# A change to a kernel

A Trainium2 kernel in raw Bass. Each change is traced through the code before it is run; then its result is given, and at the end why.

## The inputs

From the reference program:

~~~python
kernel_name = 'mk_gnn_preln_d2_gnn_r8_fe1c5e'
~~~

The reference program's inputs, by name, type and shape:

~~~text
x: float32 [6250, 128]
src: int32 [206250]
dst: int32 [206250]
edge_attr_128: float32 [206250, 128]
L0_gnn_W: float32 [128, 128]
L0_gnn_b: float32 [128]
L0_gnn_gamma: float32 [128]
L0_gnn_beta: float32 [128]
L1_gnn_u: float32 [64, 128]
L1_gnn_W1: float32 [384, 128]
L1_gnn_b1: float32 [128]
L1_gnn_W2: float32 [128, 128]
L1_gnn_b2: float32 [128]
L1_gnn_W3: float32 [128, 128]
L1_gnn_b3: float32 [128]
~~~

## The kernel

This version passes the check below. Parts that the changes do not touch are left out, as marked.

~~~python
# ... lines 1 to 3 stand in the diff
F32 = mybir.dt.float32
F32R = mybir.dt.float32r
BF16 = mybir.dt.bfloat16
F16 = mybir.dt.float16
I32 = mybir.dt.int32
I16 = mybir.dt.int16
ALU = mybir.AluOpType
ACT = mybir.ActivationFunctionType
AX = mybir.AxisListType
P = 128
GT = 5
GE = GT * P
CG = 4
CT = CG * GT
W = 32
WT = 6
CP = CT * WT
WC = 96
R = 3
QUAD = 4
EPS = 1e-5
NOWHERE = 20000.0
DB = 9
def gnn_kernel(nc, x, src, dst, edge_attr, w_gcn, b_gcn, gamma, beta, u, w1, b1, w2, b2, w3, b3, out):
    N, D = x.shape
    E = src.shape[0]
    NC = 512
    BC = NC // P
    NB = -(-N // P)
# ... lines 33 to 35 left out
    S = -(-E // (R * CT * P))
    STEPS = S + 1
    GLESS = (0, 1, 15)
    GN = STEPS - len(GLESS)
    GB = S * CG
    CC = R * S
    FULL = E // GE
    AW = N + WC
    KEYS = NB * WT
    DN = 2 * STEPS
# ... lines 46 to 56 left out
    with ExitStack() as ctx:
        def sb(name, shape, dt=F32, scope=ctx):
            return scope.enter_context(nc.sbuf_tensor(name, shape, dt))
        def bank(name, shape, scope):
# ... lines 61 to 65 left out
            def link(ins):
                count[0] += 1
                ins.then_inc(steps, 1)
                v.wait_ge(steps, count[0])
            return link
        dinv = sb("dinv", [P, NB])
        acc = sb("acc", [P, 2, AW])
# ... lines 73 to 81 left out
        dense_now = sb("dense_now", [CP, DN])
# ... lines 83 to 85 left out
        span_int = sb("span_int", [1, 2], I32)
        iota_c = sb("iota_c", [P, WC])
        iota_w = sb("iota_w", [P, W])
        ident = sb("ident", [P, P])
# ... lines 90 to 95 stand in the diff
            v.tensor_tensor(shift[:], m0, m1, ALU.subtract)
            link(v.tensor_tensor(rstd[:], s0, s1, ALU.add))
            v.tensor_scalar(mean[:], mean[:], 0.5, None, ALU.mult)
            link(v.scalar_tensor_tensor(out=shift[:], in0=shift[:], scalar=0.25, in1=shift[:],
                                        op0=ALU.mult, op1=ALU.mult))
            v.scalar_tensor_tensor(out=var[:], in0=rstd[:], scalar=1.0 / P, in1=shift[:],
                                   op0=ALU.mult, op1=ALU.add).then_inc(var_ready, 1)
# ... lines 103 to 106 left out
            v.scalar_tensor_tensor(out=shift[:], in0=mean[:], scalar=-1.0, in1=rstd[:],
                                   op0=ALU.mult, op1=ALU.mult).then_inc(norm_ready, 1)
        iota_key = sb("iota_key", [P, KEYS, 2], F16)
        iota_lo = iota_key[:, 0:P, :]
# ... lines 111 to 116 stand in the diff
        HOTS = 4
        drel_last = sb("drel_last", [P, GB, GT], I16, degree)
        iota_deg = sb("iota_deg", [P, WT, CT], I16, degree)
        iota_node = sb("iota_node", [CP, P, S], F16, degree)
# ... lines 121 to 126 left out
        hot = [sb(f"deg_hot{k}", [P, DB, WT, CT], BF16, degree) for k in range(HOTS)]
        low_hot = [sb(f"low_hot{k}", [CP, P, S], F16, degree) for k in range(R)]
        block_hot = sb("block_hot", [CP, R, NB, S], F16, degree)
        hot_ready, counted, low_made, placed_deg, deg_step = (
            sem(f"deg_{n}", degree) for n in "hot counted low_made placed step".split())
# ... lines 132 to 155 left out
        def weigh_blocks(v, r):
            whole = [CP, NB, S]
            v.tensor_tensor(block_hot[:, r], block_hot[:, r], tally[:, r * S:(r + 1) * S].unsqueeze(1)
                            .to_broadcast(whole), ALU.mult).then_inc(low_made, 1)
# ... lines 160 to 178 left out
        with ExitStack() as scope:
# ... lines 180 to 233 left out
            with nc.Block() as block:
# ... lines 235 to 329 left out
                def _(v):
# ... lines 331 to 399 left out
                    for k, first in enumerate(GLESS):
                        last = (GLESS + (STEPS,))[k + 1]
# ... lines 402 to 417 left out
                    v.scalar_tensor_tensor(out=dense_node[:, 2 * S:DN], in0=ps_x[0:CP, 3 * CC + 2 * S:3 * CC + DN],
                                           scalar=-float(WT), in1=start_all[0:CP, 1, GN:S],
                                           op0=ALU.add, op1=ALU.subtract)
                    low_nodes(v, link)
# ... lines 422 to 427 stand in the diff
                    make_low(v, 1)
                    make_hot(v, 5)
# ... lines 430 to 448 left out
                def _(act):
                    def save_turn(k):
                        act.wait_ge(turned, k + 1)
                        first = 0
                        rows = turn[k % 2] if k < 2 * R else ps_rows_t
                        if R <= k < 2 * R:
                            act.copy(rel[:, k - R], rows[:, 0:GT, 0:GB]).then_inc(turn_read, 1)
# ... lines 456 to 461 left out
                        else:
# ... lines 463 to 465 left out
                            part = slice(c * GB * GT, min((c + 1) * GB, DN * CG) * GT)
# ... lines 467 to 496 left out
                def _(pe):
                    def turn_rows(k):
# ... lines 499 to 502 left out
                        if k < R:
                            rows, by_edge = drow[:, k, :], False
                        elif k < 2 * R:
                            rows, by_edge = grow[:, k - R, :], True
                        elif k == 2 * R:
                            rows, by_edge = raw_d[:, 1, :].bitcast(F32), True
# ... lines 509 to 529 left out
                    def find_slots():
# ... lines 531 to 543 left out
                        for k in range(R):
                            first, last = (0, S) if k < 2 else (GN, S)
# ... lines 546 to 590 left out
        with ExitStack() as scope:
            ps_tally = bank("ps_tally", [P, 512], scope)
            ps_degree = bank("ps_degree", [P, 512], scope)
            with nc.If(passes > 1):
                with nc.Fori(1, passes):
                    with nc.Block() as block:
                        @block.vector
                        def _(v):
# ... lines 599 to 602 left out
                    with nc.Block() as block:
                        @block.vector
                        def _(v):
# ... lines 606 to 615 left out
                            v.tensor_tensor(dinv[:], dinv[:], ps_degree[:, 0:NB], ALU.add)
                        @block.tensor
                        def _(pe):
                            for b in range(BATCHES):
# ... lines 620 to 626 stand in the diff
            scaled = sb("scaled", [P, ROWS, NC], scope=scope)
            ps_rows = [bank(f"ps_rows{k}", [P, BC, P], scope) for k in range(ROWS)]
            ps_self = [bank(f"ps_self{k}", [P, NC], scope) for k in range(2)]
# ... lines 630 to 634 left out
            with nc.Block() as block:
                @block.gpsimd
                def _(pool):
                    pool.wait_ge(affine, 1)
                    for c in range(CHUNKS):
# ... lines 640 to 642 left out
                        pool.tensor_scalar(scaled[:, c % ROWS, 0:n], h_t[:, c * NC:c * NC + n], bn[:, 4:5], bn[:, 6:7],
                                           ALU.mult, ALU.add).then_inc(scaled_ok, 1)
                    pool.memset(acc[:, 0, NB * P:], 0.0)
                @block.tensor
                def _(pe):
# ... lines 648 to 666 left out
                def _(act):
                    act.activation(dinv[:], dinv[:], ACT.Sqrt, bias=1.0).then_inc(deg_root, 1)
                    def save_self(c):
                        n = width(c) * P
                        act.wait_ge(self_turned, c + 1)
                        act.copy(h_t[:, c * NC:c * NC + n], ps_self[c % 2][:, 0:n]).then_inc(self_saved, 1)
# ... lines 673 to 681 left out
                def _(v):
# ... lines 683 to 687 left out
                    v.tensor_tensor(bn[:, 6:7], BETA, bn[:, 5:6], ALU.subtract).then_inc(affine, 1)
                    v.wait_ge(deg_root, 1)
                    v.reciprocal(dinv[:], dinv[:]).then_inc(dinv_ok, 1)
                    v.wait_ge(dinv_ok, 1)
                    def low_part(c):
# ... lines 693 to 699 stand in the diff
                        if c >= ROWS:
                            v.wait_ge(row_out[c % ROWS], 16 * (c // ROWS))
# ... lines 702 to 711 left out
                def _(sp):
# ... lines 713 to 719 left out
        ATTRS = 8
        GATHERS = GT
# ... lines 722 to 728 stand in the diff
        FEWER_SUMS = {p: [(what, t) for what, t in pieces if what < 2] for p, pieces in SUMS.items()}
        def gathers(s):
            return 0 <= s < STEPS and s not in GLESS
        def gathered_before(s):
            return sum(gathers(k) for k in range(s))
        def chunk_of(s, j):
            if j == 2:
                return 1, gathered_before(s)
# ... lines 737 to 770 stand in the diff
            gather_in = [sem(f"gather_in{k}", scope) for k in range(GATHERS)]
            rows_saved = sem("rows_saved", scope)
            last_in = sem("last_in", scope)
            with nc.Fori(0, passes):
                with nc.Block() as block:
                    @block.vector
                    def _(v):
                        v.sem_clear(pass_step)
# ... lines 779 to 792 left out
                with nc.Fori(0, chunk_passes):
                    with nc.Block() as block:
                        @block.sync
                        def _(sp):
                            for s in (summed, rows_used, last_in, *attr_in):
# ... lines 798 to 804 stand in the diff
                            pool.dma_reset()
                            for s in (attr_hots, rows_hots, sums_saved, rows_saved, place_hots, placed, added, *gather_in):
                                pool.sem_clear(s)
                        @block.vector
                        def _(v):
                            v.sem_clear(pass_step)
# ... lines 811 to 815 left out
                    with nc.Block() as block:
                        @block.sync
                        def _(sp):
                            for a in range(CC):
                                r, c = chunk_of(*ATTR[a])
                                if a >= 2:
                                    sp.wait_ge(summed, a - 1)
# ... lines 823 to 825 left out
                                for g in range(groups, CG):
                                    sp.dma_start(attr[:, held + g, :], attr_last).then_inc(last_in, 16)
# ... lines 828 to 833 left out
                        def _(pool):
                            for s in range(GN):
                                for t in range(GT):
# ... lines 837 to 839 left out
                                    for g in range(CG):
                                        pool.indirect_dma_start(
                                            gathered[:, n % GATHERS, g, :], None, table,
                                            bass.IndirectOffsetOnAxis(ap=index[:, s * CG + g, t:t + 1], axis=0),
# ... lines 844 to 864 stand in the diff
                                    act.wait_ge(placed, attr_place(a - 1) + 1)
                                act.copy(sums_sb[:, 1, :], ps_sums[:, 1, 0:P]).then_inc(sums_saved, 1)
                            def save_rows(s):
                                k = gathered_before(s)
                                act.wait_ge(rows_used, GT * (k + 1))
                                if k >= 1:
                                    before = max(t for t in range(s) if gathers(t))
                                    act.wait_ge(placed, PLACE_NO["rows", before] + 1)
# ... lines 873 to 897 stand in the diff
                                if n >= 2:
                                    v.wait_ge(built, QUAD * (n - 1))
                                d, b = divmod(n, QUADS)
                                first = column_of(d) * CT + b * QUAD
# ... lines 902 to 908 left out
                                v.tensor_tensor(key_hot[:, n % 2],
# ... lines 910 to 912 left out
                                 .then_inc(hots, 1)
# ... lines 914 to 919 left out
                            def make_attr_hot(s, j):
                                if s + j >= 1:
                                    v.wait_ge(summed, ATTR_NO[s - 1 + j, 1 - j] + 1)
                                make_hot(attr_hot, *chunk_of(s, j)).then_inc(attr_hots, 1)
                            def make_rows_hot(s):
                                k = gathered_before(s)
                                if k >= 1:
                                    before = max(t for t in range(s) if gathers(t))
                                    v.wait_ge(summed, ATTR_NO[before, 2] + 1)
                                    v.wait_ge(rows_used, GT * k)
                                make_hot(rows_hot, 1, k).then_inc(rows_hots, 1)
                            def make_place(n, nodes):
                                if n >= 2:
                                    v.wait_ge(placed, n - 1)
# ... lines 934 to 946 stand in the diff
                            def add(what, s, r, first, last):
                                n = PLACE_NO[what, s]
# ... lines 949 to 961 stand in the diff
                                for b in range(2 * QUADS):
# ... lines 963 to 1019 stand in the diff
                                        pe.wait_ge(rows_hots, k + 1)
                                    else:
                                        pe.wait_ge(attr_hots, s * 2 + j + 1)
                                    if not (first and j == 0):
                                        pe.wait_ge(sums_saved, a)
                                    pe.wait_ge(attr_in[held], loads)
                                hot = rows_hot if j == 2 else attr_hot
# ... lines 1027 to 1030 left out
                                if t == GT - 1:
                                    ins.then_inc(summed, 1)
                            def sum_rows(k, t, first):
# ... lines 1034 to 1037 left out
                                pe.wait_ge(gather_in[t], k * (16 * CG) + 16 * CG)
                                for g in range(CG):
# ... lines 1040 to 1091 stand in the diff
                                            loads = i * 48 - (like + odd) * 24 + 16 * (a_like // 2 + 1)
# ... lines 1093 to 1110 stand in the diff
                                last = s
                                while gathers(s - 1) and gathers(s) and s % 2 and last + 2 <= STEPS\
                                        and gathers(last) and gathers(last + 1):
                                    last += 2
                                if last > s + 2:
                                    with pe.Fori((s + 1) // 2, (last + 1) // 2) as i:
                                        step(i, 1, s)
                                        step(i, 0, s + 1)
                                    s = last
# ... lines 1120 to 1135 stand in the diff
            xs = sb("xs2", [P, NB, P], scope=scope)
            stats = sb("stats2", [P, NB, 6], scope=scope)
            mean, var, rstd, shift = (sb(n, [P, NB], scope=scope) for n in ("mean2", "var2", "rstd2", "shift2"))
            w1_sb = sb("w1_sb", [P, 3, P], scope=scope)
            w2_sb, w3_sb = (sb(n, [P, P], scope=scope) for n in ("w2_sb", "w3_sb"))
            w_in, b1u_done = sem("mlp_w_in", scope), sem("mlp_b1u_done", scope)
            relu_ring, h2_ring, h2t_ring, z1_ring, z2_ring, y_ring = (
                ring(n) for n in ("relu_ring", "h2_ring", "h2t_ring", "z1_ring", "z2_ring", "y_ring"))
            ps_turn, ps_1, ps_2, ps_3 = ([bank(f"ps_{n}{k}", [P, NC], scope) for k in range(2)]
# ... lines 1145 to 1161 left out
            with nc.Block() as block:
                @block.sync
                def _(sp):
                    sp.dma_start(w1_sb[:], w1.rearrange("(k p) n -> p k n", p=P)).then_inc(w_in, 16)
                    sp.dma_start(w2_sb[:], w2).then_inc(w_in, 16)
                    sp.dma_start(w3_sb[:], w3).then_inc(w_in, 16)
# ... lines 1168 to 1171 left out
                    sp.dma_start(xs[0:TAILN, FB, :], x[FB * P:N, :]).then_inc(x_in[CHUNKS - 1], 16)
                    sp.dma_start(b3_rows[:], b3.rearrange("(a n) -> a n", a=1).to_broadcast([P, P]))\
                      .then_inc(b3_in, 16)
                    for c in range(CHUNKS):
                        sp.wait_ge(y_ready, c + 1)
                        rows_of = y_ring[:, c % 2, :].rearrange("p (b f) -> p b f", b=BC)
                        if c < CHUNKS - 1:
                            sp.dma_start(out_full[:, c * BC:(c + 1) * BC, :], rows_of).then_inc(y_out[c % 2], 16)
                        else:
                            sp.dma_start(out[FB * P:N, :], rows_of[0:TAILN, 0, :]).then_inc(y_out[c % 2], 16)
# ... lines 1182 to 1184 left out
                def _(pool):
# ... lines 1186 to 1197 left out
                def _(v):
                    link = chained(v, dve_step)
                    def add_conv(c):
                        v.wait_ge(x_in[c], 16)
                        v.wait_ge(relu_ready, c + 1)
                        for b in range(c * BC, c * BC + width(c)):
                            part = slice((b - c * BC) * P, (b - c * BC + 1) * P)
# ... lines 1205 to 1241 left out
                def _(act):
                    for c in range(CHUNKS):
# ... lines 1244 to 1250 left out
                        act.copy(acc[:, 1, c * NC:c * NC + n], ps_2[c % 2][:, 0:n]).then_inc(agg_saved, 1)
# ... lines 1252 to 1278 left out
                def _(pe):
                    for c in range(CHUNKS):
                        if c >= 2:
# ... lines 1282 to 1289 stand in the diff
                            pe.matmul(ps_3[0][:, 0:1], w1_sb[:, 2, :], U, start=True, stop=True).then_inc(b1u_done, 1)
                        n = width(c) * P
# ... lines 1292 to 1297 left out
                    for s in range(CHUNKS + M3_AT):
                        if s < CHUNKS:
# ... lines 1300 to 1302 left out
                            for k in range(width(s)):
                                part = slice(k * P, (k + 1) * P)
# ... lines 1305 to 1321 left out
                        if s >= M3_AT:
# ... lines 1323 to 1326 left out
                            for k in range(width(c)):
                                part = slice(k * P, (k + 1) * P)
# ... lines 1329 to 1352 left out
~~~

## The check

Each version is built for the chip and then run in the instruction-level simulator with its race detector on. The run must end, and the outputs must be finite and agree with the reference within bounds. A version can fail by a data race, a semaphore race, a deadlock, NaN or inf, wrong values, a read of memory that it has not written, or a refusal by the build. The simulator fills memory that was never written with NaN and refuses most reads of bytes that still belong to an earlier tile. The race detector takes semaphore waits and drains, with what follows from them, as order. Queue order serves between TensorE's matmuls and transposes, except in the row-tile case below; on another engine it does not order a compute instruction's write after an earlier compute instruction's read, whatever the distance. It also counts as data races, when nothing orders them, two engines on one PSUM bank and 32-partition quadrant, reads included; two matmuls from different row tiles of one tiling mode into one bank and quadrant; and two Pool instructions in which different Q7 cores both read or both write the same 16 partitions, the cores being counted from each operand's start partition. A wait on an engine's compute instruction covers its earlier compute instructions. Most reads of SBUF or PSUM bytes last written under another tensor's name are refused, padding included.

## Change 1, to the kernel above

~~~diff
--- before.py
+++ after.py
@@ -1,3 +1,4 @@
+import math
 from contextlib import ExitStack
 import concourse.bass as bass
 from concourse import mybir
@@ -90,6 +91,8 @@
         cols = sb("cols", [P, 8])
         B_GCN, GAMMA, BETA, B1, B2, U, b1u, eps_col = (cols[:, k:k + 1] for k in range(8))
         bn = sb("bn", [P, 8])
+        size = sb("size", [P, 3])
+        unscale = sb("unscale", [P, P])
         def layer_norm_stats(v, link, stats, mean, var, rstd, shift, var_ready, root_ready, norm_ready, meanwhile=None):
             m0, m1, s0, s1 = stats[:, :, 1], stats[:, :, 4], stats[:, :, 2], stats[:, :, 5]
             v.tensor_tensor(mean[:], m0, m1, ALU.add)
@@ -111,6 +114,18 @@
         BLOCKS = (0, 2, 1)
         def flat(tile):
             return tile[:].rearrange("p g t -> p (g t)")
+        def find_scale(v, link):
+            v.scalar_tensor_tensor(out=size[:, 0:1], in0=GAMMA, scalar=-1.0, in1=GAMMA, op0=ALU.mult, op1=ALU.max)
+            link(v.scalar_tensor_tensor(out=size[:, 1:2], in0=BETA, scalar=-1.0, in1=BETA, op0=ALU.mult, op1=ALU.max))
+            link(v.scalar_tensor_tensor(out=size[:, 0:1], in0=size[:, 0:1], scalar=math.sqrt(N) * 1.01,
+                                        in1=size[:, 1:2], op0=ALU.mult, op1=ALU.add))
+            link(v.tensor_scalar(size[:, 0:1], size[:, 0:1], 1e-25, None, ALU.max))
+            link(v.tensor_single_scalar(size[:, 0:1].bitcast(I32), size[:, 0:1].bitcast(I32), 0x7f800000, ALU.bitwise_and))
+            link(v.tensor_scalar(size[:, 1:2], size[:, 0:1], 2.0 ** -14, None, ALU.mult))
+            link(v.reciprocal(size[:, 2:3], size[:, 1:2]))
+            v.tensor_tensor(GAMMA, GAMMA, size[:, 2:3], ALU.mult)
+            v.tensor_tensor(BETA, BETA, size[:, 2:3], ALU.mult)
+            v.tensor_scalar(unscale[:], ident[:], size[:, 1:2], None, ALU.mult)
         h_t = acc[:, 0, 0:NB * P]
         xs = acc[:, 1, 0:NB * P].rearrange("p (b f) -> p b f", f=P)
         degree = ExitStack()
@@ -422,6 +437,8 @@
                     def bn_part(c):
                         v.wait_ge(lin_saved, c + 1)
                         return v.bn_stats(bstats[:, c, :], h_t[:, c * NC:min(N, (c + 1) * NC)])
+                    v.wait_ge(w_in, 16 * W_LOADS)
+                    find_scale(v, link)
                     make_low(v, 0)
                     make_hot(v, 4)
                     bn_part(0)
@@ -620,7 +637,7 @@
                                 count(pe, b, ps_tally)
                             place_degrees(pe, ps_degree)
         degree.close()
-        table_sb = sb("table_sb", [P, NB, 2, P], F32R)
+        table_sb = sb("table_sb", [P, NB, 2, P], F16)
         ROWS = 3
         with ExitStack() as scope:
             row_ring = sb("row_ring", [P, ROWS, BC, P], scope=scope)
@@ -693,7 +710,7 @@
                         n = width(c)
                         v.wait_ge(high_ready, c + 1)
                         v.tensor_tensor(table_sb[:, c * BC:c * BC + n, 1, :], row_ring[:, c % ROWS, 0:n, :],
-                                        table_sb[:, c * BC:c * BC + n, 0, :].bitcast(F32), ALU.subtract)\
+                                        table_sb[:, c * BC:c * BC + n, 0, :], ALU.subtract)\
                          .then_inc(low_ready, 1)
                     for c in range(CHUNKS):
                         n = width(c)
@@ -722,7 +739,10 @@
         QUADS = CT // QUAD
         PAIRS = CT // 2
         LAG = 2
-        PART = [range(NB * j // CT, NB * (j + 1) // CT) for j in range(CT)]
+        SLOTS = 2 * CP
+        TILES = 2 * CT
+        WIN = 2 * P
+        PART = [range(2 * NB * j // TILES, 2 * NB * (j + 1) // TILES) for j in range(TILES)]
         SUMS = {1: [(0, 0), (0, 1)], 3: [(0, 2), (0, 3)], 5: [(0, 4), (3, 0)], 7: [(3, 1)], 8: [(1, 0), (1, 1)],
                 10: [(1, 2), (1, 3)], 12: [(1, 4), (3, 2)], 14: [(2, 0), (2, 1)], 16: [(2, 2), (2, 3)],
                 18: [(2, 4), (3, 3)], 19: [(3, 4)]}
@@ -737,34 +757,33 @@
             return (2 * j, s) if s < S else (1, GN + j)
         ATTR = [(s, j) for s in range(STEPS) for j in range(3 if gathers(s) else 2)]
         ATTR_NO = {what: a for a, what in enumerate(ATTR)}
-        PLACES = [(what, t) for s in range(STEPS + 1) for what, t in (
-                      ("rows", s - 1), ("dense0", s - 1), ("attr0", s), ("attr1", s), ("dense1", s - 1))
+        PLACES = [(what, t) for s in range(STEPS + 2) for what, t in (
+                      ("rows", s - 1), ("dense0", s - 2), ("attr0", s), ("attr1", s), ("dense1", s - 2))
                   if 0 <= t < STEPS and (what != "rows" or gathers(t))]
         PLACE_NO = {what: n for n, what in enumerate(PLACES)}
-        def place_bank(n):
-            what, s = PLACES[n]
-            return int(what == "attr1" or what == "dense1" and s < STEPS - 1)
+        def place_bank(what, s):
+            return (s + (what == "rows")) % 2
         def attr_place(a):
             s, j = ATTR[a]
             return PLACE_NO["rows" if j == 2 else f"attr{j}", s]
         with ExitStack() as scope:
-            counts_sb = [sb(f"counts_sb{k}", [P, NB, CP], F32R, scope) for k in range(2)]
+            counts_sb = [sb(f"counts_sb{k}", [P, NB, SLOTS], F16, scope) for k in range(2)]
             lo_hot = sb("lo_hot", [P, 2, 2, P, 2], BF16, scope)
             key_hot = sb("key_hot", [P, 2, 2, KEYS, 2], BF16, scope)
             attr_hot = sb("attr_hot", [P, GT, CG, W], scope=scope)
             rows_hot = sb("rows_hot", [P, GT, CG, W], scope=scope)
             place_hot = sb("place_hot", [P, 2, WC], scope=scope)
-            product = sb("product", [CP, P], scope=scope)
-            product_low = sb("product_low", [CP, P], scope=scope)
+            product_t = sb("product_t", [P, SLOTS], scope=scope)
+            product = sb("product", [CP, 2, P], scope=scope)
             sums_sb = sb("sums_sb", [P, 2, P], scope=scope)
             attr = sb("attr", [P, ATTRS, GE], scope=scope)
             gathered = sb("gathered", [P, GATHERS, CG, P], scope=scope)
             ps_counts = [bank(f"ps_counts{k}", [P, 2, 512], scope) for k in range(2)]
             ps_product = [bank(f"ps_product{k}", [P, 512], scope) for k in range(2)]
             ps_sums = bank("ps_sums", [P, 2, 512], scope)
-            (pass_step, hots, built, saved, multiplied, low_saved, product_ready, attr_hots, summed, sums_saved, place_hots,
+            (pass_step, hots, built, saved, multiplied, product_saved, product_turned, product_ready, attr_hots, summed, sums_saved, place_hots,
              placed, added) = (sem(n, scope) for n in (
-                "pass_step", "hots", "built", "saved", "multiplied", "low_saved", "product_ready", "attr_hots", "summed",
+                "pass_step", "hots", "built", "saved", "multiplied", "product_saved", "product_turned", "product_ready", "attr_hots", "summed",
                 "sums_saved", "place_hots", "placed", "added"))
             rows_used, rows_hots = sem("rows_used", scope), sem("rows_hots", scope)
             attr_in = [sem(f"attr_in{k}", scope) for k in range(2)]
@@ -798,7 +817,7 @@
                                 sp.sem_clear(s)
                         @block.scalar
                         def _(act):
-                            for s in (hots, built, saved, multiplied, low_saved, product_ready):
+                            for s in (hots, built, saved, multiplied, product_saved, product_turned, product_ready):
                                 act.sem_clear(s)
                         @block.gpsimd
                         def _(pool):
@@ -844,21 +863,20 @@
                                         ).then_inc(gather_in[n % GATHERS], 16)
                         @block.scalar
                         def _(act):
-                            def save_pair(d, k):
-                                n = d * PAIRS + k
+                            def save_pair(s, k):
+                                n = s * 2 * PAIRS + k
                                 act.wait_ge(built, 2 * n + 2)
-                                if k == 0 and d >= 2:
-                                    act.wait_ge(multiplied, d - 1)
-                                act.copy(counts_sb[d % 2][:, :, 2 * k * WT:(2 * k + 2) * WT]
+                                if k == 0 and s >= 2:
+                                    act.wait_ge(multiplied, s - 1)
+                                act.copy(counts_sb[s % 2][:, :, 2 * k * WT:(2 * k + 2) * WT]
                                          .rearrange("p h (t n) -> p t h n", n=WT),
                                          ps_counts[n % 2][:, :, 0:KEYS].rearrange("p t (h n) -> p t h n", n=WT))\
                                    .then_inc(saved, 1)
-                            def save_low(d):
-                                act.wait_ge(multiplied, d + 1)
-                                if d >= 1:
-                                    act.wait_ge(product_ready, d)
-                                act.copy(product_low[:], ps_product[d % 2][0:CP, P:2 * P])\
-                                   .then_inc(low_saved, 1)
+                            def save_product(s):
+                                act.wait_ge(multiplied, s + 1)
+                                if s >= 1:
+                                    act.wait_ge(product_turned, s)
+                                act.copy(product_t[:], ps_product[s % 2][:, 0:SLOTS]).then_inc(product_saved, 1)
                             def save_sums(a):
                                 act.wait_ge(summed, a + 1)
                                 if a >= 1:
@@ -873,25 +891,24 @@
                                 act.copy(sums_sb[:, 0, :], ps_sums[:, 0, 0:P]).then_inc(rows_saved, 1)
                             for s in range(STEPS):
                                 for p in range(2 * PAIRS):
-                                    save_pair(2 * s + p // PAIRS, p % PAIRS)
-                                    if p == 0 and s >= 1:
-                                        save_low(2 * s - 2)
+                                    save_pair(s, p)
+                                    if p == 0:
+                                        if s >= 2:
+                                            save_product(s - 2)
                                         if gathers(s - 1):
                                             save_rows(s - 1)
                                     if p == 6:
                                         save_sums(ATTR_NO[s, 0])
-                                    if p == 10 and s >= 1:
-                                        save_low(2 * s - 1)
                                     if p == 13:
                                         save_sums(ATTR_NO[s, 1])
                                     if p == 19 and gathers(s):
                                         save_sums(ATTR_NO[s, 2])
                             save_rows(STEPS - 1)
-                            save_low(DN - 2)
-                            save_low(DN - 1)
+                            save_product(STEPS - 2)
+                            save_product(STEPS - 1)
                         @block.vector
                         def _(v):
-                            regs = [[v.alloc_register(f"start{k}_{j}") for j in range(R)] for k in range(2)]
+                            regs = [[v.alloc_register(f"start{k}_{j}") for j in range(R)] for k in range(3)]
                             def column_of(d):
                                 return d % 2 * S + d // 2 if d < 2 * S else d
                             def make_quad(n):
@@ -934,13 +951,15 @@
                                 rows = nodes.shape[0]
                                 v.tensor_scalar(place_hot[0:rows, n % 2, :], iota_c[0:rows, :], nodes, None,
                                                 ALU.is_equal).then_inc(place_hots, 1)
-                            def join(d):
-                                v.wait_ge(low_saved, d + 1)
-                                if d >= 1:
-                                    v.wait_ge(placed, PLACE_NO[f"dense{(d - 1) % 2}", (d - 1) // 2] + 1)
-                                v.tensor_tensor(product[:], ps_product[d % 2][0:CP, 0:P], product_low[:], ALU.add).then_inc(product_ready, 1)
-                                column = column_of(d)
-                                make_place(PLACE_NO[f"dense{d % 2}", d // 2], dense_now[:, column:column + 1])
+                            def take_product(s):
+                                v.wait_ge(product_turned, s + 1)
+                                if s >= 1:
+                                    v.wait_ge(placed, PLACE_NO["dense1", s - 1] + 1)
+                                v.tensor_copy(product[:], ps_product[s % 2][0:CP, 0:2 * P].rearrange("p (j f) -> p j f", j=2))\
+                                 .then_inc(product_ready, 1)
+                            def make_dense_place(s, j):
+                                column = column_of(2 * s + j)
+                                make_place(PLACE_NO[f"dense{j}", s], dense_now[:, column:column + 1])
                             def make_attr_place(s, j):
                                 r, c = chunk_of(s, j)
                                 make_place(attr_place(ATTR_NO[s, j]), slot_now[:, r, c:c + 1])
@@ -949,13 +968,13 @@
                                 v.wait_ge(placed, n + 1)
                                 if n >= 1:
                                     v.wait_ge(added, n)
-                                start = v.snap(regs[s % 2][r], min_val=0, max_val=N)
+                                start = v.snap(regs[s % 3][r], min_val=0, max_val=N)
                                 win = acc[:, first:last, bass.ds(start, WC)]
-                                new = ps_product[place_bank(n)][:, 2 * P + first * WC:2 * P + last * WC]\
+                                new = ps_product[place_bank(what, s)][:, WIN + first * WC:WIN + last * WC]\
                                     .rearrange("p (a n) -> p a n", n=WC)
                                 v.tensor_tensor(win, win, new, ALU.add).then_inc(added, 1)
                             def load_starts(s):
-                                v.load(regs[s % 2], starts_int[0:1, s, :])
+                                v.load(regs[s % 3], starts_int[0:1, s, :])
                             make_attr_hot(0, 0)
                             for s in range(STEPS):
                                 late = gathers(s - 1)
@@ -963,57 +982,66 @@
                                     make_quad(2 * QUADS * s + b)
                                     if b == 1 and gathers(s):
                                         make_rows_hot(s)
-                                    if b == 2 and s >= 1:
-                                        join(2 * s - 2)
+                                    if b == 2 and s >= 2:
+                                        take_product(s - 2)
+                                        make_dense_place(s - 2, 0)
                                     if b == 3:
                                         if late:
                                             add("rows", s - 1, 1, 0, 2)
                                         make_attr_place(s, 0)
                                     if b == 4:
-                                        if s >= 1:
-                                            add("dense0", s - 1, 0, 0, 1)
+                                        if s >= 2:
+                                            add("dense0", s - 2, 0, 0, 1)
                                         make_attr_hot(s, 1)
                                     if b == 5:
                                         load_starts(s)
                                         add("attr0", s, 0, 1, 2)
                                         make_attr_place(s, 1)
                                     if b == 7:
-                                        if s >= 1:
-                                            join(2 * s - 1)
+                                        if s >= 2:
+                                            make_dense_place(s - 2, 1)
                                         if s < STEPS - 1:
                                             make_attr_hot(s + 1, 0)
                                     if b == 8:
                                         add("attr1", s, 2, 1, 2)
                                     if b == 9:
-                                        if s >= 1:
-                                            add("dense1", s - 1, 2, 0, 1)
+                                        if s >= 2:
+                                            add("dense1", s - 2, 2, 0, 1)
                                         if gathers(s):
                                             make_attr_place(s, 2)
                             s = STEPS - 1
-                            join(DN - 2)
                             add("rows", s, 1, 0, 2)
-                            add("dense0", s, 0, 0, 1)
-                            join(DN - 1)
-                            add("dense1", s, 2, 0, 1)
+                            for t in (s - 1, s):
+                                take_product(t)
+                                make_dense_place(t, 0)
+                                make_dense_place(t, 1)
+                                add("dense0", t, 0, 0, 1)
+                                add("dense1", t, 2, 0, 1)
                         @block.tensor
                         def _(pe):
-                            def build(s, half, q, first):
-                                pair = half * PAIRS + q // 2
+                            def build(s, q, first):
+                                pair = q // 2
                                 if q % 2 == 0 and not (first and pair < 2):
                                     pe.wait_ge(saved, s * (2 * PAIRS) + pair - 1)
-                                n = half * CT + q
                                 if q % QUAD == 0:
-                                    pe.wait_ge(hots, s * (2 * QUADS) + n // QUAD + 1)
-                                b, part, c = n // QUAD % 2, n % QUAD // 2, n % 2
-                                pe.matmul(ps_counts[n // 2 % 2][:, c, 0:KEYS], lo_hot[:, b, part, :, c],
+                                    pe.wait_ge(hots, s * (2 * QUADS) + q // QUAD + 1)
+                                b, part, c = q // QUAD % 2, q % QUAD // 2, q % 2
+                                pe.matmul(ps_counts[pair % 2][:, c, 0:KEYS], lo_hot[:, b, part, :, c],
                                           key_hot[:, b, part, :, c], start=True, stop=True).then_inc(built, 1)
-                            def multiply(half, blocks):
-                                for h in blocks:
-                                    ins = pe.matmul(ps_product[half][0:CP, 0:2 * P], counts_sb[half][:, h, :],
-                                                    table_sb[:, h, :, :].rearrange("p a f -> p (a f)"),
-                                                    start=(h == 0), stop=(h == NB - 1))
-                                if blocks[-1] == NB - 1:
+                            def multiply(side, parts):
+                                for part in parts:
+                                    h, low = divmod(part, 2)
+                                    ins = pe.matmul(ps_product[side][:, 0:SLOTS], table_sb[:, h, low, :],
+                                                    counts_sb[side][:, h, :], start=(part == 0),
+                                                    stop=(part == 2 * NB - 1))
+                                if parts[-1] == 2 * NB - 1:
                                     ins.then_inc(multiplied, 1)
+                            def turn_product(s, side):
+                                pe.wait_ge(product_saved, s + 1)
+                                for j in range(2):
+                                    ins = pe.transpose(ps_product[side][0:CP, j * P:(j + 1) * P],
+                                                       product_t[:, j * CP:(j + 1) * CP], ident[:])
+                                ins.then_inc(product_turned, 1)
                             def sum_attr(s, k, a, held, loads, j, t, first):
                                 if t == 0:
                                     if j == 2:
@@ -1040,52 +1068,51 @@
                                     ins = pe.matmul(ps_sums[g * W:(g + 1) * W, 0, 0:P], rows_hot[:, t, g, :],
                                                     gathered[:, t, g, :], start=(t == 0), stop=(t == GT - 1))
                                 ins.then_inc(rows_used, 1)
-                            def place(what, n, side, first, last=False):
+                            def place(what, n, hot, side, first=False):
                                 pe.wait_ge(place_hots, n + 1)
-                                if not (first and what == "attr0"):
+                                if not first:
                                     pe.wait_ge(added, n)
-                                bank = ps_product[int(what in ("attr1", "dense1") and not last)]
+                                bank = ps_product[side]
                                 if what in ("dense0", "dense1"):
-                                    half = int(what == "dense1")
-                                    ins = pe.matmul(bank[:, 2 * P:2 * P + WC], product[:],
-                                                    place_hot[0:CP, side, :], start=True, stop=True)
+                                    ins = pe.matmul(bank[:, WIN:WIN + WC], product[:, int(what == "dense1"), :],
+                                                    place_hot[0:CP, hot, :], start=True, stop=True)
                                 else:
                                     for k in range(0 if what == "rows" else 1, 2):
-                                        ins = pe.matmul(bank[:, 2 * P + k * WC:2 * P + (k + 1) * WC], sums_sb[:, k, :],
-                                                        place_hot[:, side, :], start=True, stop=True)
+                                        ins = pe.matmul(bank[:, WIN + k * WC:WIN + (k + 1) * WC], sums_sb[:, k, :],
+                                                        place_hot[:, hot, :], start=True, stop=True)
                                 ins.then_inc(placed, 1)
-                            def place_rows(s, k, a, n, side):
+                            def place_rows(s, k, a, n, hot, side):
                                 pe.wait_ge(sums_saved, a)
                                 pe.wait_ge(rows_saved, k)
-                                pe.wait_ge(product_ready, s * 2 - 1)
-                                place("rows", n, side, False)
-                            def place_dense(s, n, side, half):
-                                pe.wait_ge(product_ready, s * 2 - 1 + half)
-                                place(f"dense{half}", n, side, False)
-                            def place_attr(s, a, n, side, j, first):
+                                pe.wait_ge(product_ready, s - 1)
+                                place("rows", n, hot, side)
+                            def place_dense(s, n, hot, side, j):
+                                pe.wait_ge(product_ready, s - 1)
+                                place(f"dense{j}", n, hot, side)
+                            def place_attr(s, a, n, hot, side, j, old):
                                 pe.wait_ge(sums_saved, a + 1)
-                                if not first:
-                                    pe.wait_ge(product_ready, s * 2 - 1 + j)
-                                place(f"attr{j}", n, side, first)
+                                if old:
+                                    pe.wait_ge(product_ready, s - 1)
+                                place(f"attr{j}", n, hot, side, not old and n == 0)
                             def step(i, odd, like):
                                 s, first = i * 2 - odd, like == 0
                                 k = s - like + gathered_before(like)
                                 a0 = s * 3 - like * 3 + ATTR_NO[like, 0]
                                 late = gathers(like - 1)
-                                n_like = PLACE_NO["attr0", like] - (0 if first else 1 + late)
+                                old = like >= 2
+                                n_like = PLACE_NO["attr0", like] - (1 + late if old else 0)
                                 n0 = s * 5 - like * 5 + n_like
+                                side = like % 2
                                 for p in range(2 * PAIRS):
-                                    half, pair = divmod(p, PAIRS)
-                                    for q in (2 * pair, 2 * pair + 1):
-                                        build(s, half, q, first)
-                                        if q == LAG and half == 0 and not first:
+                                    for q in (2 * p, 2 * p + 1):
+                                        build(s, q, first)
+                                        if q == LAG and not first:
                                             pe.wait_ge(saved, s * (2 * PAIRS))
                                             pe.wait_ge(added, n0)
-                                        if q == LAG and half == 1:
-                                            pe.wait_ge(saved, s * (2 * PAIRS) + PAIRS)
-                                            pe.wait_ge(added, 1 if first else n0 + 2 + late)
-                                        if not first or half == 1 and q >= LAG:
-                                            multiply((half + (q >= LAG)) % 2, PART[(q - LAG) % CT])
+                                        if q >= LAG and not first:
+                                            multiply(1 - side, PART[q - LAG])
+                                        if q < LAG and old:
+                                            multiply(side, PART[TILES - LAG + q])
                                     for what, t in (SUMS if gathers(like) else FEWER_SUMS).get(p, ()):
                                         if what < 3:
                                             a_like = ATTR_NO[like, what]
@@ -1093,18 +1120,19 @@
                                             sum_attr(s, k, a0 + what, a_like % 2, loads, what, t, first)
                                         else:
                                             sum_rows(k, t, gathered_before(like) == 0)
+                                    if p == 3 and old:
+                                        turn_product(s - 2, side)
                                     if p == 5 and late:
-                                        place_rows(s, k, a0, n0, n_like % 2)
-                                    if p == 6 and not first:
-                                        place_dense(s, n0 + late, (n_like + late) % 2, 0)
+                                        place_rows(s, k, a0, n0, n_like % 2, side)
+                                    if p == 6 and old:
+                                        place_dense(s, n0 + late, (n_like + late) % 2, side, 0)
+                                    n = 1 + late if old else 0
                                     if p == 8:
-                                        n = 0 if first else 1 + late
-                                        place_attr(s, a0, n0 + n, (n_like + n) % 2, 0, first)
+                                        place_attr(s, a0, n0 + n, (n_like + n) % 2, side, 0, old)
                                     if p == 15:
-                                        n = 1 if first else 2 + late
-                                        place_attr(s, a0 + 1, n0 + n, (n_like + n) % 2, 1, first)
-                                    if p == 16 and not first:
-                                        place_dense(s, n0 + 3 + late, (n_like + 3 + late) % 2, 1)
+                                        place_attr(s, a0 + 1, n0 + n + 1, (n_like + n + 1) % 2, side, 1, old)
+                                    if p == 16 and old:
+                                        place_dense(s, n0 + n + 2, (n_like + n + 2) % 2, side, 1)
                             assert PART[0][0] == 0
                             s = 0
                             while s < STEPS:
@@ -1120,16 +1148,22 @@
                                 else:
                                     step((s + 1) // 2, s % 2, s)
                                     s += 1
+                            s, side, n = STEPS, STEPS % 2, PLACE_NO["rows", STEPS - 1]
                             for q in range(LAG):
-                                multiply(0, PART[CT - LAG + q])
-                            pe.wait_ge(saved, PAIRS * DN)
-                            pe.wait_ge(added, PLACE_NO["dense1", STEPS - 2] + 1)
-                            multiply(1, range(NB))
-                            s, n = STEPS, PLACE_NO["rows", STEPS - 1]
-                            place_rows(s, GN, CC, n, n % 2)
-                            place_dense(s, n + 1, (n + 1) % 2, 0)
-                            pe.wait_ge(product_ready, DN)
-                            place("dense1", n + 2, n % 2, False, last=True)
+                                multiply(side, PART[TILES - LAG + q])
+                            pe.wait_ge(saved, 2 * PAIRS * STEPS)
+                            pe.wait_ge(added, n)
+                            for q, part in enumerate(PART):
+                                multiply(1 - side, part)
+                                if q == 10:
+                                    turn_product(s - 2, side)
+                                if q == 20:
+                                    place_rows(s, GN, CC, n, n % 2, side)
+                                    place_dense(s, n + 1, (n + 1) % 2, side, 0)
+                                    place_dense(s, n + 2, n % 2, side, 1)
+                            turn_product(s - 1, 1 - side)
+                            place_dense(s + 1, n + 3, (n + 3) % 2, 1 - side, 0)
+                            place_dense(s + 1, n + 4, (n + 4) % 2, 1 - side, 1)
         with ExitStack() as scope:
             def ring(name):
                 return sb(name, [P, 2, NC], scope=scope)
@@ -1282,8 +1316,8 @@
                             pe.wait_ge(relu_ready, c - 1)
                         for k in range(width(c)):
                             b = c * BC + k
-                            ins = pe.transpose(ps_turn[c % 2][:, k * P:(k + 1) * P], acc[:, 0, b * P:(b + 1) * P],
-                                               ident[:])
+                            ins = pe.matmul(ps_turn[c % 2][:, k * P:(k + 1) * P], acc[:, 0, b * P:(b + 1) * P],
+                                            unscale[:], start=True, stop=True)
                         ins.then_inc(conv_turned, 1)
                         if c == 0:
                             pe.wait_ge(w_in, 48)
~~~

### Trace

1. The diff, hunk by hunk.
 - `import math`; new SBUF tensors `size` [P,3] and `unscale` [P,P].
 - `find_scale(v, link)`: scales GAMMA and BETA in place by a power of two and fills `unscale`. It is called after a wait on `w_in`.
 - `table_sb` goes from F32R to F16; the low part subtracts without a bitcast.
 - Constants SLOTS = 240, TILES = 40, WIN = 256. PART is now over 2·NB half-blocks. PLACES delays the dense places by one more step, and `place_bank` goes by step parity.
 - `counts_sb` becomes [P,NB,240] F16; `product_t` [P,240] and `product` [CP,2,P] are new; semaphores `product_saved` and `product_turned` replace `low_saved`.
 - ACT: `save_product` replaces `save_low`.
 - DVE: three register sets, `take_product` and `make_dense_place` replace `join`, and the tail is rewritten.
 - PE: `build`, `multiply`, `turn_product`, the places, `step` and the tail are rewritten.
 - MLP: the transpose of `acc` becomes a matmul with `unscale`.

2. `find_scale`. Is any read in it unordered after its write? The first operation writes `size[:,0:1]` without a link and the second is linked, so the wait covers both. The third to the seventh are each linked before the next reads. The last three read `size` columns already waited for and write GAMMA, BETA and `unscale` separately. The readers printed for these three are in later blocks. The wait that covers `ident` on this engine stands in left-out lines. The check closes as far as printed.

3. Is the fp16 range safe? The bound is sqrt(N)·1.01·|gamma| + |beta|. Masking with 0x7f800000 keeps its power of two, so division by 2^-14 of that gives less than 2^15, below fp16's maximum. The MLP matmul computes `acc` block transposed times diag(`size[:,1]`), which undoes the scale per feature. No range fault.

4. Shapes of the new product. `multiply` has stationary `table_sb[:, h, low, :]` (128 columns) and moving `counts_sb[side][:, h, :]` (240 columns), into columns 0:240. The turn writes [120,128] twice, into columns 0:256. Windows take 256 to 448 of 512. All fit one bank. The counts are small integers, exact in fp16.

5. Does a place with `start=True` clear the `has_written` bits of an open product group? The Trainium skill's PSUM page says that such a matmul clears the whole bank on its quadrants. In step s the open group from q = 2 is in bank 1-side; rows s-1, dense s-2 and attr s all use bank side. The tail of the s-2 group runs in bank side at q = 0 and 1, before the turn at p = 3 and the places from p = 5. No clash.

6. Starting the group at q = 2 waits `saved` ≥ 20s and `added` ≥ n0. For s = 2 PLACES gives attr0/attr1 of 0 as 0, 1, of 1 as 2, 3, and dense0 of 0 as 4, so n_like = 5 - 1 = 4: every add of step 1 on bank 1 is done. For like = 3, late is true and each step has five places, matching `s * 5 - like * 5`. Closed by `pe.wait_ge(added, n0)`.

7. Buffers. `save_pair(s, 0)` overwrites `counts_sb[s % 2]` after `multiplied` ≥ s-1, met when PE finishes product s-2 at q = 1. `product_t` is guarded by `product_turned` ≥ s, and `product` by `placed` for dense1 of s-1. Start registers: step s loads set s%3 at b = 5, while dense1 of s-2 uses (s-2)%3 at b = 9, which is a different set. All close.

8. A middle step, s = 5 (all places present), for cycles.
 - PE at p = 3 turns product 3 after `product_saved` ≥ 4, which ACT gives after its pair 0.
 - DVE at b = 2 runs `take_product(3)`, raising `product_ready` to 4.
 - PE at p = 5 runs `place_rows`, waiting `product_ready` ≥ s-1 = 4. Then DVE at b = 3 adds rows.
 - PE at p = 6 places dense0 with rows added; DVE at b = 4 adds it. attr0, attr1 and dense1 follow at p = 8, 15, 16 and b = 5, 8, 9.
 - Each quad that PE needs is made before the add on which DVE blocks; for instance quad 8 is made before `add("attr1")`, and PE reaches p = 15 with quad 7.
 Here the take precedes the rows add, so the middle step runs.

9. The tail on DVE. In the loop `take_product(s - 2)` runs for s up to STEPS-1, so the last one taken is STEPS-3 and `product_ready` stands at STEPS-2. After the loop, s = STEPS-1 and the order is:
 `add("rows", s, 1, 0, 2)`
 `for t in (s - 1, s):` `take_product(t)` ...
 The add begins with `v.wait_ge(placed, n + 1)` for n = PLACE_NO["rows", STEPS-1].

10. The tail on PE. With s = STEPS, the last parts of product STEPS-2 are multiplied, and `pe.wait_ge(added, n)` is met by the adds of the last step. At q == 10 `turn_product(s - 2, side)` waits `product_saved` ≥ STEPS-1. ACT supplies it: `save_rows(STEPS - 1)` and then `save_product(STEPS - 2)`, neither needing the new rows place. At q == 20 `place_rows(s, GN, CC, n, n % 2, side)` executes `pe.wait_ge(product_ready, s - 1)`, that is STEPS-1.

11. Can that wait be met? `product_ready` is incremented only in `take_product` among the printed lines, and ACT clears it between passes. It needs `take_product(STEPS - 2)`, which stands on DVE behind `add("rows", STEPS - 1)`. That add waits for `placed` n+1, which only the PE `place_rows` can raise, since every earlier place has already been counted. PE waits on DVE and DVE waits on PE. The removed `join(DN - 2)` stood before the rows add and fed the old product wait; its replacement stands after it.

12. Could an earlier increment stand in? For concrete numbers take STEPS = 17: the takes in the loop are for 0..14, giving `product_ready` = 15; PE asks 16; DVE is held at the rows add. No other engine issues a take. The cycle closes on every schedule.

13. Remaining places. The final product STEPS-1 uses `counts_sb[1 - side]` and bank 1-side, and its dense places take numbers n+3 and n+4 as PLACES lists them. The hot sides n%2, (n+1)%2, n%2, (n+3)%2 and (n+4)%2 match `make_place`. The MLP matmul reads `unscale`, written long before under its own name. No other fault appears, and no race is met before the tail.

14. Weighing: the steady state is ordered and its banks are separate, but the tail has a certain circular wait between `product_ready` on PE and `placed` on DVE. The forecast is a deadlock in the last part of the dense pass.

Verdict before the run: it deadlocks (chance of passing: 3 in 100).

### Result

The version deadlocked.

~~~text
DeadlockException: Deadlock detected!
simulate(): machine quiescent with 5 timeline(s) still parked — deadlock:
  Core 0: DVE waits for PE, PE waits for DVE.
  The program has branches, so an instruction said to be still to come may never run.
  Core 0: DVE is stuck at I-7836 (EventSemaphore, just before kernel.py:975): placed (Sem170) is 132 and must be >= 133. PE I-7961 (Matmult, kernel.py:1081) adds 1 on each pass of its loop, and PE is stuck in that loop at I-11005; 46 more instructions would add to it.
  Core 0: PE is stuck at I-11005 (EventSemaphore, just before kernel.py:1081): product_ready (Sem165) is 26 and must be >= 27. DVE I-5274 (TensorCopy, kernel.py:958) adds 1 on each pass of its loop, and DVE is stuck in that loop at I-7836; 27 more instructions would add to it.
  Core 0: ACT is stuck at I-5141 (EventSemaphore, just before kernel.py:879): multiplied (Sem162) is 27 and must be >= 28. PE I-8243 (Matmult, kernel.py:1034) adds 1 on each pass of its loop, and PE is stuck in that loop at I-11005; 9 more instructions would add to it.
  Core 0: PL is stuck at I-11088 (EventSemaphore, just after kernel.py:860): barrier_Pool_Activation_PE_DVE_SP_gather (Sem96) is 1 and must be >= 4. ACT I-1725 (Drain) adds 1 on each pass of its loop, and ACT is stuck in that loop at I-5141; 15 more instructions would add to it.
  ... the rest is left out
~~~

## Trying a fix

Steps 10 and 11 found it: DVE is parked in add("rows") on placed 132 of 133, and PE in place_rows on product_ready 26 of 27. The repair has to raise product_ready to 27 before that add, so take_product(s - 1) must stand first, as the loop has it.

~~~diff
--- before.py
+++ after.py
@@ -1011,7 +1011,9 @@
                                             make_attr_place(s, 2)
                             s = STEPS - 1
+                            take_product(s - 1)
                             add("rows", s, 1, 0, 2)
                             for t in (s - 1, s):
-                                take_product(t)
+                                if t == s:
+                                    take_product(t)
                                 make_dense_place(t, 0)
                                 make_dense_place(t, 1)
~~~

The early take needs only the turn at q == 10 and dense1 of the step before it, both due without the rows add. PE then places rows, and the adds keep their numbers. The last take still follows dense1 of STEPS - 2. Counts are unchanged, each product is taken once. The remaining risk is a race or value fault in the final places or the scaling, never reached before; the code shows none. Chance of passing: 87 in 100.

The patched version passed the check.

The passing run confirms the cure: only the first tail take moves ahead of the rows add. A chip did not run the patched version. It adds no order beyond what PE's `product_ready` wait already demanded, and gives up no part of the change. The forecast's "or the scaling, never reached before" is too wide: `find_scale` had already run, and only the `unscale` matmul still lay ahead.

## Why change 1 failed

Each engine executes its own waits in order, so a take behind an add cannot release the place that the add awaits; the rule comes from the code and the message. Before the change, `join(DN - 2)` stood ahead of the rows add. A chip, not run, would hang too, since the Trainium skill's page Debugging Trainium Hangs names unsatisfiable semaphore waits as a cause of hangs.

The trace in hindsight. Steps 9 to 11 decided it, and they hold. Step 12's 17 is an illustration; the real STEPS is 28, and the gap is one either way. Step 10's claim that ACT supplies `product_saved` is borne out: ACT is parked at the following `multiplied` wait. Step 2 leaves the wait covering `ident` to left-out lines. The patched version keeps the scaling, fp16 table, banks and register sets of steps 2 to 7 and passes, so those closures hold in the simulator, as do the final places of step 13.

To carry over. When a software pipeline is given one more step of lag, write out the drain after the loop as each engine's sequence of waits and increments, and check that the producer of each count an engine awaits does not stand behind a wait on that engine's own next result.
